# A change to a kernel

A Trainium2 kernel in raw Bass. Each change is traced through the code before it is run; then its result is given, and at the end why.

## The inputs

From the reference program:

~~~python
kernel_name = 'mk_dlrm_tower_d1_rec_r8_f699b3'
~~~

The reference program's inputs, by name, type and shape:

~~~text
dense_ctx: float32 [2048, 16]
ids: int32 [2048, 27]
tbl_0: float32 [125000, 128]
tbl_1: float32 [12500, 128]
tbl_2: float32 [12500, 128]
tbl_3: float32 [1000, 128]
tbl_4: float32 [12500, 128]
tbl_5: float32 [1000, 128]
tbl_6: float32 [12500, 128]
tbl_7: float32 [1000, 128]
tbl_8: float32 [1000, 128]
tbl_9: float32 [12500, 128]
tbl_10: float32 [1250, 128]
tbl_11: float32 [1000, 128]
tbl_12: float32 [12500, 128]
tbl_13: float32 [1000, 128]
tbl_14: float32 [1000, 128]
tbl_15: float32 [1000, 128]
tbl_16: float32 [1250, 128]
tbl_17: float32 [12500, 128]
tbl_18: float32 [1250, 128]
tbl_19: float32 [12500, 128]
tbl_20: float32 [12500, 128]
tbl_21: float32 [1250, 128]
tbl_22: float32 [1000, 128]
tbl_23: float32 [1000, 128]
tbl_24: float32 [1000, 128]
tbl_25: float32 [1000, 128]
tbl_26: float32 [1000, 128]
W_top1: float32 [367, 512]
b_top1: float32 [512]
W_top2: float32 [512, 256]
b_top2: float32 [256]
W_top3: float32 [256, 1]
~~~

## The kernel

This version passes the check below.

~~~python
from contextlib import ExitStack
import numpy as np
import concourse.bass as bass
from concourse import mybir
F32 = mybir.dt.float32
F32R = mybir.dt.float32r
I32 = mybir.dt.int32
ALU = mybir.AluOpType
ACT = mybir.ActivationFunctionType
P = 128
BATCH = 2048
NF = 27
DIM = 128
DENSE = 16
HID1, HID2 = 512, 256
M1, M2 = HID1 // P, HID2 // P
TILES = 2
PAIR = TILES * P
PAIRS = BATCH // PAIR
LAST = PAIRS - 1
VOCAB_ONEHOT = 1000
ROWS = 125
ROWS_PER = VOCAB_ONEHOT // ROWS
ONEHOT = [3, 5, 7, 8, 11, 13, 14, 15, 22, 23, 26]
GATHERED = [f for f in range(NF) if f not in ONEHOT]
NG, NO = len(GATHERED), len(ONEHOT)
SLOT_FEATURE = GATHERED + ONEHOT
ONEHOT_RING = 3
SETS = [list(range(NO // 2)), list(range(NO // 2, NO))]
HELD = max(len(features) for features in SETS)
LOOKUPS = [(0, 0, 2), (1, 0, 1), (1, 1, 2), (0, 2, 2), (1, 3, 2), (0, 4, 2), (1, 5, 2), (0, 6, 2), (1, 7, 1)]
IDS_SLOTS = 5
EMB_BANKS = 3
TURNS_A_BANK = 4
TURN_BANKS = -(-NG // TURNS_A_BANK)
def list_lookups():
    out, pieces = [], 0
    for group, p0, pairs in LOOKUPS:
        for k in SETS[group]:
            out.append((p0, k, p0, pairs, pieces))
            pieces += pairs
    return out
LOOKUP_LIST = list_lookups()
def list_banks():
    out = []
    for p in range(PAIRS):
        looks = [("look", i) for i, lookup in enumerate(LOOKUP_LIST) if lookup[0] == p]
        turns = [[("turn", p * TILES + t, n) for n in range(TURN_BANKS)] for t in range(TILES)]
        cut = len(looks) * 3 // 5
        end = len(looks) - 1 if p == 0 else len(looks)
        out += looks[:cut] + turns[0] + looks[cut:end] + turns[1] + looks[end:]
    return out
BANK_LIST = list_banks()
BANK_INDEX = {bank: i for i, bank in enumerate(BANK_LIST)}
HALVES, ABREAST = 2, 2
QUARTERS = HALVES * ABREAST
GROUPS = P // QUARTERS
GRAM_COLS = ABREAST * NF
HALF_ROWS = P // HALVES
GRAM_PART = HALF_ROWS + GRAM_COLS
GROUPS_A_BANK = 8
GRAM_BANKS = 2
TILE_GRAMS = GROUPS // GROUPS_A_BANK
PAIR_GRAMS = TILES * TILE_GRAMS
RUN = TILES * GROUPS
SHIFTS = 14
FIRSTS = NF - 1
STEP_FIRSTS = (9, 9, 8)
STEPS = len(STEP_FIRSTS)
DENSE_PART = 0
DENSE_AT = 32
STORE_ROWS = 32
PAD = STORE_ROWS - NF
DRAM_ROWS = NF + 2 * PAD
MLP_CHUNKS = M1 + TILES
LAST_CHUNKS = M1 + 1
STAGES = 4
NQ = P
QUAD = 1
DENSE_COLUMN = (STEPS - 1) * P + DENSE_PART
def product_place(first, shift):
    step = min(first // STEP_FIRSTS[0], STEPS - 1)
    place = (shift - 1) * STEP_FIRSTS[step] + first - step * STEP_FIRSTS[0]
    if step == STEPS - 1:
        place += DENSE
    return step, place
def folded_pairs():
    seen, out = set(), []
    for first in range(FIRSTS):
        for shift in range(1, SHIFTS + 1):
            row, other = divmod(first * NF + first + shift, NF)
            pair = frozenset((row, other))
            if pair in seen:
                continue
            seen.add(pair)
            step, place = product_place(first, shift)
            slot = row if place >= row else row - NF
            out.append((step * P + place - slot, slot, other))
    assert len(out) == NF * (NF - 1) // 2
    return out
def build(nc, dense_t, ids_rows, ids_onehot, gathered_tables, onehot_tables, w1, w2, w3, b1, b2, out):
    with ExitStack() as ctx:
        def sb(name, shape, dt=F32):
            return ctx.enter_context(nc.sbuf_tensor(name, shape, dt))
        def sem(name):
            return ctx.enter_context(nc.semaphore(name))
        def bank(name):
            return ctx.enter_context(nc.psum_tensor(name, [P, 512], F32))
        idx = sb("idx", [P, PAIRS, TILES * NG], I32)
        ids_b = sb("ids_b", [P, IDS_SLOTS, TILES * PAIR], I32)
        rows = sb("rows", [P, TILES, NG, DIM])
        emb = sb("emb", [P, TILES, P, NF])
        gram = sb("gram", [P, ABREAST, NF, RUN])
        z = sb("z", [P, STEPS, PAIR])
        table_hi = sb("table_hi", [P, NO, ROWS_PER, DIM], F32R)
        table_lo = sb("table_lo", [P, NO, ROWS_PER, DIM], F32R)
        onehot = sb("onehot", [P, ONEHOT_RING, ROWS_PER * PAIR], F32R)
        ident = sb("ident", [P, P])
        w1_sb = sb("w1_sb", [P, STEPS, HID1])
        w2_sb = sb("w2_sb", [P, M1, HID2])
        columns = sb("columns", [P, M2 + M1 + M2])
        w3_sb = columns[:, 0:M2]
        b1_sb = columns[:, M2:M2 + M1]
        b2_sb = columns[:, M2 + M1:]
        rows23 = sb("rows23", [P, 2, HID2])
        b2_row, w3_row = rows23[:, 0, :], rows23[:, 1, :]
        dense = sb("dense", [P, 2, PAIR])
        held = sb("held", [P, HELD, PAIR])
        h1 = sb("h1", [P, M1, PAIR])
        y = sb("y", [P, 2, TILES])
        row_id_i = z[:, STEPS - 1, 0:ROWS_PER].bitcast(I32)
        products = nc.dram_tensor("products", (2, DRAM_ROWS, NF, QUARTERS, RUN), F32)
        last_products = nc.dram_tensor("last_products", (TILES, DRAM_ROWS, NF, QUARTERS, GROUPS), F32)
        part = ROWS_PER * DIM
        gram_flat = gram[:, :, :, :].rearrange("p s j g -> p (s j g)")
        stages = [gram_flat[0:ROWS, k * part:(k + 1) * part] for k in range(STAGES - 1)]
        stages.append(h1[0:ROWS, :, :].rearrange("p m b -> p (m b)"))
        first_ids_i = rows23[0:NO, :, :].rearrange("k p b -> k (p b)").bitcast(I32)
        first_ids = z[0:NO, 0:2, :].rearrange("k p b -> k (p b)")
        emb_ps = [bank(f"emb_ps{i}") for i in range(EMB_BANKS)]
        gram_ps = [bank(f"gram_ps{i}") for i in range(GRAM_BANKS)]
        mlp_ps = [bank(f"mlp_ps{i}") for i in range(2)]
        row_id = bank("row_id")
        spread_ps = mlp_ps
        HALF_TABLE = part // GRAM_BANKS
        idx_loaded = [sem(f"idx_loaded{i}") for i in range(2)]
        ids_first = sem("ids_first")
        ids_first_f = sem("ids_first_f")
        ids_spread = sem("ids_spread")
        ids_loaded = [sem(f"ids_loaded{i}") for i in range(IDS_SLOTS)]
        table_loaded = [sem(f"table_loaded{i}") for i in range(NO)]
        weights_loaded = sem("weights_loaded")
        dense_loaded = [sem(f"dense_loaded{i}") for i in range(2)]
        dense_placed = sem("dense_placed")
        held_taken = sem("held_taken")
        held_placed = sem("held_placed")
        gathered = [[sem(f"gathered{t}_{i}") for i in range(TURN_BANKS)] for t in range(TILES)]
        ident_steps = sem("ident_steps")
        table_rounded = sem("table_rounded")
        table_shown = sem("table_shown")
        table_split = sem("table_split")
        numbered = sem("numbered")
        onehot_ready = sem("onehot_ready")
        onehot_read = sem("onehot_read")
        turned = sem("turned")
        emb_taken = sem("emb_taken")
        gram_full = sem("gram_full")
        gram_taken = sem("gram_taken")
        products_out = sem("products_out")
        z_loaded = sem("z_loaded")
        last_z_loaded = [sem(f"last_z_loaded{t}") for t in range(TILES)]
        last_products_out = [sem(f"last_products_out{t}") for t in range(TILES)]
        mlp_full = sem("mlp_full")
        mlp_taken = sem("mlp_taken")
        columns_loaded = sem("columns_loaded")
        rows_spread = sem("rows_spread")
        rows_placed = sem("rows_placed")
        biased = sem("biased")
        scored = sem("scored")
        y_stored = [sem(f"y_stored{i}") for i in range(2)]
        Z_LOADS = STEPS
        TABLE_PARTS = ((0, 120), (120, ROWS))
        def step_places(step):
            first = DENSE if step == STEPS - 1 else 0
            return first, first + STEP_FIRSTS[step] * SHIFTS
        def stored_rows(q):
            half, s = divmod(q, ABREAST)
            row = half * HALF_ROWS + s * NF
            pad = PAD if q == QUARTERS - 1 else 0
            return row - pad, row - pad + STORE_ROWS, PAD - pad
        def turn_bank(n):
            return n * TURNS_A_BANK, min(TURNS_A_BANK, NG - n * TURNS_A_BANK)
        def turns_before(p, t, n=0):
            return (p * TILES + t) * TURN_BANKS + n
        def pieces_by(i):
            return LOOKUP_LIST[i][4] + LOOKUP_LIST[i][3]
        def tile_end(p, t):
            last = BANK_INDEX[("turn", p * TILES + t, TURN_BANKS - 1)]
            looks = [BANK_INDEX[("look", i)] for i, lookup in enumerate(LOOKUP_LIST) if lookup[0] == p]
            return max([last] + looks) + 1
        def store_position(engine, t, q):
            row, end, to = stored_rows(q)
            engine.dma_start(last_products[t, to:to + STORE_ROWS, :, q, :],
                             gram[row:end, q % ABREAST, :, t * GROUPS:(t + 1) * GROUPS]
                             ).then_inc(last_products_out[t], 16)
        block = ctx.enter_context(nc.Block())
        @block.sync
        def _(sp):
            def load_ids(i):
                _, k, p0, pairs, _ = LOOKUP_LIST[i]
                if i - NO >= IDS_SLOTS:
                    sp.wait_ge(onehot_ready, pieces_by(i - IDS_SLOTS))
                slot = (i - NO) % IDS_SLOTS
                width = pairs * PAIR
                sp.dma_start(ids_b[:, slot, 0:width], ids_onehot[k:k + 1, p0 * PAIR:p0 * PAIR + width]
                             .rearrange("k b -> (k b)").partition_broadcast(P)).then_inc(ids_loaded[slot], 16)
            def lookups_of(p):
                return [i for i, lookup in enumerate(LOOKUP_LIST) if lookup[0] == p]
            def load_dense(p):
                if p >= 2:
                    sp.wait_ge(dense_placed, p - 1)
                sp.dma_start(dense[DENSE_AT:DENSE_AT + DENSE, p % 2, :], dense_t[:, p * PAIR:(p + 1) * PAIR]
                             ).then_inc(dense_loaded[p % 2], 16)
            def load_table(n):
                if n >= STAGES:
                    sp.wait_ge(table_split, (n - STAGES + 1) * GRAM_BANKS)
                table = onehot_tables[n].rearrange("(p j) d -> p (j d)", j=ROWS_PER)
                for p0, p1 in TABLE_PARTS:
                    sp.dma_start(stages[n % STAGES][p0:p1, :], table[p0:p1, :]).then_inc(table_loaded[n], 16)
            def store_products(p):
                sp.wait_ge(gram_taken, (p + 1) * PAIR_GRAMS)
                for q in range(QUARTERS):
                    row, end, to = stored_rows(q)
                    sp.dma_start(products[p % 2, to:to + STORE_ROWS, :, q, :], gram[row:end, q % ABREAST, :, :]
                                 ).then_inc(products_out, 16)
            def entries(p, step):
                first = step * STEP_FIRSTS[0]
                offset = ((p % 2 * DRAM_ROWS + PAD) * NF + first * (NF + 1) + 1) * PAIR
                return bass.AP(products, offset, [[PAIR, SHIFTS], [(NF + 1) * PAIR, STEP_FIRSTS[step]], [1, PAIR]])
            def store_tile(t):
                sp.wait_ge(gram_taken, LAST * PAIR_GRAMS + (t + 1) * TILE_GRAMS)
                for q in range(QUARTERS if t == 0 else QUARTERS // 2):
                    store_position(sp, t, q)
            def tile_entries(t, step):
                first = step * STEP_FIRSTS[0]
                offset = ((t * DRAM_ROWS + PAD) * NF + first * (NF + 1) + 1) * P
                return bass.AP(last_products, offset, [[P, SHIFTS], [(NF + 1) * P, STEP_FIRSTS[step]], [1, P]])
            def load_tile_z(t):
                sp.wait_ge(mlp_full, (LAST - 1) * MLP_CHUNKS + M1)
                sp.wait_ge(last_products_out[t], QUARTERS * 16)
                c0 = t * P
                for step in range(STEPS):
                    first, end = step_places(step)
                    sp.dma_start(z[first:end, step, c0:c0 + P], tile_entries(t, step)).then_inc(last_z_loaded[t], 16)
            def load_z(p):
                if p > 0:
                    sp.wait_ge(mlp_full, (p - 1) * MLP_CHUNKS + M1)
                sp.wait_ge(products_out, (p + 1) * QUARTERS * 16)
                for step in range(STEPS):
                    first, end = step_places(step)
                    sp.dma_start(z[first:end, step, :], entries(p, step)).then_inc(z_loaded, 16)
            def store_y(p):
                sp.wait_ge(scored, (p + 1) * TILES)
                sp.dma_start(out[p * PAIR:(p + 1) * PAIR, :].rearrange("(s t) o -> s (t o)", t=TILES), y[:, p % 2, :]
                             ).then_inc(y_stored[p % 2], 16)
            def store_tile_y(t):
                sp.wait_ge(scored, LAST * TILES + t + 1)
                first = LAST * PAIR + t * P
                sp.dma_start(out[first:first + P, :], y[:, LAST % 2, t:t + 1]).then_inc(y_stored[LAST % 2], 16)
            sp.dma_start(idx[:, 0, :], ids_rows[0, :, :]).then_inc(idx_loaded[0], 16)
            sp.dma_start(first_ids_i, ids_onehot[:, 0:2 * PAIR]).then_inc(ids_first, 16)
            for n in range(NO):
                load_table(n)
                if n == STAGES - 1:
                    for dst, src in ((w3_sb, w3), (b1_sb, b1), (b2_sb, b2)):
                        sp.dma_start(dst, src).then_inc(columns_loaded, 16)
            sp.dma_start(idx[:, 1:PAIRS, :], ids_rows[1:PAIRS, :, :].rearrange("a p f -> p a f")
                         ).then_inc(idx_loaded[1], 16)
            for dst, src in ((w1_sb[:], w1), (w2_sb[:], w2)):
                sp.dma_start(dst, src).then_inc(weights_loaded, 16)
            load_dense(0)
            load_dense(1)
            for i in lookups_of(1)[:IDS_SLOTS]:
                load_ids(i)
            for p in range(PAIRS):
                if p > 0:
                    for i in lookups_of(p)[IDS_SLOTS:]:
                        load_ids(i)
                    store_products(p - 1)
                    load_z(p - 1)
                    if p + 1 < PAIRS:
                        load_dense(p + 1)
                if 0 < p < LAST:
                    for i in lookups_of(p + 1)[:IDS_SLOTS]:
                        load_ids(i)
                if 0 < p < PAIRS - 1:
                    store_y(p - 1)
            store_tile(0)
            load_tile_z(0)
            store_y(LAST - 1)
            store_tile(1)
            load_tile_z(1)
            for t in range(TILES):
                store_tile_y(t)
            for par in range(2):
                sp.wait_ge(y_stored[par], 16 * (PAIRS // 2 + (TILES - 1 if par == LAST % 2 else 0)))
        @block.gpsimd
        def _(pool):
            nc.gpsimd.memset(ident[:], 0.0).then_inc(ident_steps, 1)
            nc.gpsimd.iota(row_id_i[:], pattern=[[1, ROWS_PER]], base=0,
                           channel_multiplier=ROWS_PER).then_inc(ident_steps, 1)
            pool.wait_ge(ident_steps, 2)
            nc.gpsimd.affine_select(out=ident[:], in_=ident[:], compare_op=ALU.not_equal, fill=1.0,
                                    base=0, pattern=[[-1, P]], channel_multiplier=1).then_inc(ident_steps, 1)
            def lookups_done(p, n):
                looks = [i for i, lookup in enumerate(LOOKUP_LIST) if lookup[0] == p]
                pool.wait_ge(onehot_read, pieces_by(looks[:n][-1] if n else looks[-1]))
            def keep_back(p, t, f):
                n = f // TURNS_A_BANK
                if p > 0 and f % TURNS_A_BANK == 0:
                    pool.wait_ge(turned, turns_before(p - 1, t, n + 1))
                if p == 0:
                    if (t, f) == (0, 12):
                        lookups_done(0, 1)
                    elif (t, f) == (1, 0):
                        lookups_done(0, 2)
                    elif (t, f) == (1, 8):
                        lookups_done(0, 3)
                elif p == 1:
                    if (t, f) == (0, 8):
                        lookups_done(0, NO - 2)
                    elif (t, f) == (1, 0):
                        pool.wait_ge(gram_full, TILE_GRAMS)
                    elif (t, f) == (1, 8):
                        lookups_done(1, 2)
                elif t == 0:
                    chunk = (p - 2) * MLP_CHUNKS
                    grams = (p - 1) * PAIR_GRAMS
                    if f == 0:
                        lookups_done(p - 1, 0)
                    elif f == 2:
                        pool.wait_ge(mlp_full, chunk + M1 // 2)
                    elif f == 4:
                        pool.wait_ge(mlp_full, chunk + M1)
                    elif f == 6:
                        pool.wait_ge(turned, turns_before(p, 0))
                    elif f == 8:
                        pool.wait_ge(mlp_full, chunk + M1 + TILES)
                    elif f == 10:
                        pool.wait_ge(gram_full, grams + TILE_GRAMS // 2)
                    elif f == 12:
                        pool.wait_ge(gram_full, grams + TILE_GRAMS)
                    elif f == 14:
                        pool.wait_ge(gram_full, grams + TILE_GRAMS + TILE_GRAMS // 2)
                elif f == 0:
                    pool.wait_ge(gram_full, p * PAIR_GRAMS)
                elif f == 4:
                    lookups_done(p, 1)
                elif f == 6:
                    lookups_done(p, 2)
                elif f == 8:
                    lookups_done(p, 3)
                elif f == 10:
                    pool.wait_ge(turned, turns_before(p, 1))
                elif f == 12:
                    lookups_done(p, 4)
                elif f == 14:
                    lookups_done(p, 5)
            for p in range(PAIRS):
                if p < 2:
                    pool.wait_ge(idx_loaded[p], 16)
                for t in range(TILES):
                    for n in range(TURN_BANKS):
                        first, size = turn_bank(n)
                        for f in range(first, first + size):
                            if f % 2 == 0:
                                keep_back(p, t, f)
                            col = t * NG + f
                            pool.indirect_dma_start(
                                out=rows[:, t, f, :], out_offset=None, in_=gathered_tables[f],
                                in_offset=bass.IndirectOffsetOnAxis(ap=idx[:, p, col:col + 1], axis=0),
                            ).then_inc(gathered[t][n], 16)
        @block.tensor
        def _(pe):
            def free_emb_bank(bank):
                b = BANK_INDEX[bank]
                if b >= EMB_BANKS:
                    pe.wait_ge(emb_taken, b - EMB_BANKS + 1)
                return emb_ps[b % EMB_BANKS]
            def look_up(i):
                _, k, p0, pairs, piece = LOOKUP_LIST[i]
                ps = free_emb_bank(("look", i))
                if i < NO:
                    pe.wait_ge(table_split, (k + 1) * GRAM_BANKS)
                chunks = ROWS_PER // pairs
                width = pairs * PAIR
                for part in range(pairs):
                    pe.wait_ge(onehot_ready, piece + part + 1)
                    columns = onehot[0:ROWS, (piece + part) % ONEHOT_RING, :].rearrange("p (j b) -> p j b", b=width)
                    for c in range(chunks):
                        j = part * chunks + c
                        nc.tensor.matmul(ps[:, 0:width], table_hi[0:ROWS, k, j, :], columns[:, c, :],
                                         start=j == 0, stop=False)
                        last = nc.tensor.matmul(ps[:, 0:width], table_lo[0:ROWS, k, j, :], columns[:, c, :],
                                                start=False, stop=j == ROWS_PER - 1)
                    last.then_inc(onehot_read, 1)
            def turn(p, t):
                for n in range(TURN_BANKS):
                    ps = free_emb_bank(("turn", p * TILES + t, n))
                    first, size = turn_bank(n)
                    pe.wait_ge(gathered[t][n], (p + 1) * 16 * size)
                    for f in range(size):
                        last = nc.tensor.transpose(ps[:, f * P:(f + 1) * P], rows[:, t, first + f, :], ident[:])
                    last.then_inc(turned, 1)
            def gram_products(p, t):
                pe.wait_ge(emb_taken, tile_end(p, t))
                for i in range(TILE_GRAMS):
                    a = p * PAIR_GRAMS + t * TILE_GRAMS + i
                    if a >= GRAM_BANKS:
                        pe.wait_ge(gram_taken, a - GRAM_BANKS + 1)
                    ps = gram_ps[a % GRAM_BANKS]
                    for b in range(GROUPS_A_BANK):
                        group = i * GROUPS_A_BANK + b
                        for half in range(HALVES):
                            first = group * QUARTERS + half * ABREAST
                            samples = emb[:, t, first:first + ABREAST, :].rearrange("d s f -> d (s f)")
                            last = nc.tensor.matmul(
                                ps[half * HALF_ROWS:half * HALF_ROWS + GRAM_COLS, b * GRAM_COLS:(b + 1) * GRAM_COLS],
                                samples, samples, start=True, stop=True)
                    last.then_inc(gram_full, 1)
            def layer1(p, t0, c0, c1):
                pe.wait_ge(dense_placed, p + 1)
                for m in range(M1):
                    if m >= 2:
                        pe.wait_ge(mlp_taken, (p + t0) * M1 + m - 1)
                    elif p + t0 > 0:
                        pe.wait_ge(scored, p * TILES + 1 if t0 else (p - 1) * TILES + m + 1)
                    ps = mlp_ps[m % 2]
                    for s in range(STEPS):
                        k = P if s == STEPS - 1 else STEP_FIRSTS[s] * SHIFTS
                        last = nc.tensor.matmul(ps[:, 0:c1 - c0], w1_sb[0:k, s, m * P:(m + 1) * P], z[0:k, s, c0:c1],
                                                start=s == 0, stop=s == STEPS - 1)
                    last.then_inc(mlp_full, 1)
            def layer2(p, t0, t1):
                pe.wait_ge(mlp_taken, (p + t0) * M1 + M1)
                for t in range(t0, t1):
                    for k in range(M1):
                        last = nc.tensor.matmul(mlp_ps[t][:, 0:HID2], h1[:, k, t * P:(t + 1) * P], w2_sb[:, k, :],
                                                start=k == 0, stop=k == M1 - 1)
                    last.then_inc(mlp_full, 1)
            def spread_rows():
                pe.wait_ge(columns_loaded, 3 * 16)
                for n, column in enumerate((b2_sb, w3_sb)):
                    for m in range(M2):
                        c0 = n * HID2 + m * P
                        last = nc.tensor.matmul(mlp_ps[0][:, c0:c0 + P], column[:, m:m + 1].broadcast_to([P, P]),
                                                ident[:], start=True, stop=True)
                last.then_inc(rows_spread, 1)
            def spread_ids(k):
                width = LOOKUP_LIST[k][3] * PAIR
                nc.tensor.matmul(spread_ps[k % len(spread_ps)][0:ROWS, 0:width],
                                 ident[0:NO, k:k + 1].broadcast_to([NO, ROWS]), first_ids[:, 0:width],
                                 start=True, stop=True).then_inc(ids_spread, 1)
            pe.wait_ge(ident_steps, 3)
            pe.wait_ge(ids_first_f, 1)
            for k in range(len(spread_ps)):
                spread_ids(k)
            for p in range(PAIRS):
                looks = [i for i, lookup in enumerate(LOOKUP_LIST) if lookup[0] == p]
                for i in looks:
                    if i == looks[len(looks) * 3 // 5]:
                        turn(p, 0)
                    if p == 0 and i == looks[-1]:
                        turn(p, 1)
                    look_up(i)
                    if i + len(spread_ps) < NO:
                        spread_ids(i + len(spread_ps))
                if p == LAST:
                    gram_products(p, 0)
                if p > 0:
                    if p == 1:
                        pe.wait_ge(weights_loaded, 2 * 16)
                        pe.wait_ge(rows_placed, 1)
                    pe.wait_ge(z_loaded, p * Z_LOADS * 16)
                    layer1(p - 1, 0, 0, PAIR)
                if 0 < p < LAST:
                    turn(p, 1)
                if p > 0:
                    layer2(p - 1, 0, TILES)
                else:
                    spread_rows()
                if p < LAST:
                    gram_products(p, 0)
                if p == LAST:
                    turn(p, 1)
                gram_products(p, 1)
            for t in range(TILES):
                pe.wait_ge(last_z_loaded[t], Z_LOADS * 16)
                layer1(LAST, t, t * P, (t + 1) * P)
                layer2(LAST, t, t + 1)
        @block.vector
        def _(dve):
            def make_onehot(i, part):
                _, k, p0, pairs, piece = LOOKUP_LIST[i]
                width = pairs * PAIR
                chunks = ROWS_PER // pairs
                if i < NO:
                    dve.wait_ge(ids_spread, k + 1)
                    ids, row = spread_ps[k % len(spread_ps)][0:ROWS, 0:width], row_id_i
                else:
                    slot = (i - NO) % IDS_SLOTS
                    dve.wait_ge(ids_loaded[slot], ((i - NO) // IDS_SLOTS + 1) * 16)
                    ids, row = ids_b[0:ROWS, slot, 0:width], row_id
                seq = piece + part
                if seq >= ONEHOT_RING:
                    dve.wait_ge(onehot_read, seq - ONEHOT_RING + 1)
                operands = [ids.unsqueeze(1).broadcast_to([ROWS, chunks, width]),
                            row[0:ROWS, part * chunks:(part + 1) * chunks].unsqueeze(2).broadcast_to(
                                [ROWS, chunks, width])]
                if i < NO:
                    operands.reverse()
                nc.vector.tensor_tensor(
                    onehot[0:ROWS, seq % ONEHOT_RING, :].rearrange("p (j b) -> p j b", b=width),
                    *operands, ALU.is_equal).then_inc(onehot_ready, 1)
            dve.wait_ge(ids_first, 16)
            nc.vector.tensor_copy(first_ids, first_ids_i).then_inc(ids_first_f, 1)
            dve.wait_ge(ident_steps, 2)
            nc.vector.tensor_copy(row_id[:, 0:ROWS_PER], row_id_i[:]).then_inc(numbered, 1)
            dve.wait_ge(numbered, 1)
            for n in range(NO):
                make_onehot(n, 0)
                dve.wait_ge(table_loaded[n], 16 * len(TABLE_PARTS))
                for i in range(GRAM_BANKS):
                    dve.wait_ge(table_shown, n * GRAM_BANKS + i + 1)
                    c0 = i * HALF_TABLE
                    nc.vector.tensor_tensor(
                        table_lo[0:ROWS, n, :, :].rearrange("p j d -> p (j d)")[:, c0:c0 + HALF_TABLE],
                        stages[n % STAGES][:, c0:c0 + HALF_TABLE], gram_ps[i][0:ROWS, 0:HALF_TABLE],
                        ALU.subtract).then_inc(table_split, 1)
                for part in range(1, LOOKUP_LIST[n][3]):
                    make_onehot(n, part)
            def score(p, t):
                n = p * TILES + t
                chunk = LAST * MLP_CHUNKS + t * LAST_CHUNKS if p == LAST else p * MLP_CHUNKS + t
                dve.wait_ge(mlp_full, chunk + M1 + 1)
                ps = mlp_ps[t][:, 0:HID2]
                nc.vector.tensor_tensor(ps, ps, b2_row, ALU.add).then_inc(biased, 1)
                dve.wait_ge(biased, n + 1)
                if p >= 2:
                    dve.wait_ge(y_stored[p % 2], p // 2 * 16)
                nc.vector.scalar_tensor_tensor(ps, ps, 0.0, w3_row, ALU.max, ALU.mult,
                                               accum_out=y[:, p % 2, t:t + 1]).then_inc(scored, 1)
            dve.wait_ge(rows_placed, 1)
            for p in range(1, PAIRS):
                pieces = [(i, part) for i, lookup in enumerate(LOOKUP_LIST) if lookup[0] == p
                          for part in range(lookup[3])]
                for i, part in pieces[:ONEHOT_RING]:
                    make_onehot(i, part)
                if p >= 2:
                    for t in range(TILES):
                        score(p - 2, t)
                for i, part in pieces[ONEHOT_RING:]:
                    make_onehot(i, part)
            for p in (LAST - 1, LAST):
                for t in range(TILES):
                    score(p, t)
        @block.scalar
        def _(act):
            def round_table(n):
                act.wait_ge(table_loaded[n], 16 * len(TABLE_PARTS))
                rounded = table_hi[0:ROWS, n, :, :].rearrange("p j d -> p (j d)")
                nc.scalar.copy(rounded, stages[n % STAGES]).then_inc(table_rounded, 1)
            def show_table(n):
                rounded = table_hi[0:ROWS, n, :, :].rearrange("p j d -> p (j d)")
                act.wait_ge(table_rounded, n + 1)
                for i in range(GRAM_BANKS):
                    if n > 0:
                        act.wait_ge(table_split, (n - 1) * GRAM_BANKS + i + 1)
                    c0 = i * HALF_TABLE
                    nc.scalar.copy(gram_ps[i][0:ROWS, 0:HALF_TABLE], rounded[:, c0:c0 + HALF_TABLE].bitcast(F32)
                                   ).then_inc(table_shown, 1)
            def take_lookup(i):
                _, k, _, pairs, _ = LOOKUP_LIST[i]
                act.wait_ge(onehot_read, pieces_by(i))
                ps = emb_ps[BANK_INDEX[("look", i)] % EMB_BANKS]
                if pairs == 2:
                    nc.scalar.copy(held[:, k if k < len(SETS[0]) else k - len(SETS[0]), :], ps[:, PAIR:2 * PAIR]).then_inc(held_taken, 1)
                nc.scalar.copy(emb[:, :, :, NG + k], ps[:, 0:PAIR].rearrange("d (t b) -> d t b", t=TILES)
                               ).then_inc(emb_taken, 1)
            def place_held(p):
                for n, (group, p0, pairs) in enumerate(LOOKUPS):
                    if p0 == p - 1 and pairs == 2:
                        act.wait_ge(held_taken, sum((pairs - 1) * len(SETS[g]) for g, _, pairs in LOOKUPS[:n + 1]))
                        slot, size = NG + SETS[group][0], len(SETS[group])
                        nc.scalar.copy(emb[:, :, :, slot:slot + size].rearrange("d t b f -> d (t b) f"),
                                       held[:, 0:size, :].rearrange("d f b -> d b f")).then_inc(held_placed, 1)
                        act.wait_ge(held_placed, sum(pairs - 1 for _, _, pairs in LOOKUPS[:n + 1]))
            def take_turned(p, t):
                for n in range(TURN_BANKS):
                    act.wait_ge(turned, turns_before(p, t, n + 1))
                    first, size = turn_bank(n)
                    ps = emb_ps[BANK_INDEX[("turn", p * TILES + t, n)] % EMB_BANKS]
                    nc.scalar.copy(emb[:, t, :, first:first + size],
                                   ps[:, 0:size * P].rearrange("d (f b) -> d b f", f=size)).then_inc(emb_taken, 1)
            def take_gram(p, t):
                if t == 0 and p > 0:
                    act.wait_ge(products_out, p * QUARTERS * 16)
                for i in range(TILE_GRAMS):
                    a = p * PAIR_GRAMS + t * TILE_GRAMS + i
                    act.wait_ge(gram_full, a + 1)
                    g0 = t * GROUPS + i * GROUPS_A_BANK
                    nc.scalar.copy(
                        gram[0:GRAM_PART, :, :, g0:g0 + GROUPS_A_BANK].rearrange("r s j g -> r (s j) g"),
                        gram_ps[a % GRAM_BANKS][0:GRAM_PART, 0:GROUPS_A_BANK * GRAM_COLS].rearrange(
                            "r (g c) -> r c g", c=GRAM_COLS)).then_inc(gram_taken, 1)
            def take_layer1(chunk, c0, c1):
                for m in range(M1):
                    act.wait_ge(mlp_full, chunk + m + 1)
                    columns_in = mlp_ps[m % 2][:, 0:c1 - c0]
                    if c1 - c0 == PAIR:
                        samples = columns_in.rearrange("p (r t g) -> p t g r", r=QUARTERS // TILES, t=TILES)
                        placed = h1[:, m, :].rearrange("p (t g r) -> p t g r", t=TILES, r=QUARTERS // TILES)
                    else:
                        samples = columns_in.rearrange("p (q g) -> p g q", q=QUARTERS)
                        placed = h1[:, m, c0:c1].rearrange("p (g q) -> p g q", q=QUARTERS)
                    nc.scalar.activation(placed, samples, ACT.Relu, bias=b1_sb[:, m:m + 1]).then_inc(mlp_taken, 1)
            def place_dense(p):
                act.wait_ge(dense_loaded[p % 2], (p // 2 + 1) * 16)
                spans = [(0, PAIR)] if p < LAST else [(t * P, (t + 1) * P) for t in range(TILES)]
                for c0, c1 in spans:
                    last = nc.scalar.copy(
                        z[DENSE_PART:DENSE_PART + DENSE, STEPS - 1, c0:c1].rearrange("d (q g) -> d q g", q=QUARTERS),
                        dense[DENSE_AT:DENSE_AT + DENSE, p % 2, c0:c1].rearrange("d (g q) -> d q g", q=QUARTERS))
                last.then_inc(dense_placed, 1)
            ahead = EMB_BANKS + 1
            for n in range(ahead):
                round_table(n)
                if n < 2:
                    show_table(n)
            for p in range(PAIRS):
                place_held(p)
                looks = [i for i, lookup in enumerate(LOOKUP_LIST) if lookup[0] == p]
                for i in looks:
                    if i == looks[len(looks) * 3 // 5]:
                        take_turned(p, 0)
                    if p == 0 and i == looks[-1]:
                        take_turned(p, 1)
                    take_lookup(i)
                    if i + 2 < NO:
                        show_table(i + 2)
                    if i + ahead < NO:
                        round_table(i + ahead)
                if p == LAST:
                    take_gram(p, 0)
                chunk = (p - 1) * MLP_CHUNKS
                if p > 0:
                    take_layer1(chunk, 0, PAIR)
                place_dense(p)
                if 0 < p < LAST:
                    take_turned(p, 1)
                if p == 0:
                    act.wait_ge(rows_spread, 1)
                    nc.scalar.copy(rows23[:, :, :].rearrange("p n h -> p (n h)"), mlp_ps[0][:, :]
                                   ).then_inc(rows_placed, 1)
                if p == 0:
                    act.wait_ge(table_split, NO * GRAM_BANKS)
                if p < LAST:
                    take_gram(p, 0)
                if p == LAST:
                    take_turned(p, 1)
                take_gram(p, 1)
            act.wait_ge(gram_taken, PAIRS * PAIR_GRAMS)
            for q in range(QUARTERS // 2, QUARTERS):
                store_position(act, TILES - 1, q)
            for t in range(TILES):
                take_layer1(LAST * MLP_CHUNKS + t * LAST_CHUNKS, t * P, (t + 1) * P)
def layer1_layout(w):
    laid = np.zeros((STEPS, P, HID1), w.dtype)
    for c, row, other in folded_pairs():
        i, j = sorted((SLOT_FEATURE[row], SLOT_FEATURE[other]))
        n = i * NF - i * (i + 1) // 2 + (j - i - 1)
        laid[c // NQ, (c % NQ) * QUAD + row] = w[n]
    q = DENSE_COLUMN % NQ
    laid[DENSE_COLUMN // NQ, q * QUAD:q * QUAD + DENSE] = w[NF * (NF - 1) // 2:]
    return laid.transpose(1, 0, 2)
def kernel(**inputs):
    import concourse.bacc as bacc
    from concourse.bass_utils import run_bass_kernel_spmd
    a = {k: np.asarray(v) for k, v in inputs.items()}
    ids = a["ids"]
    nc = bacc.Bacc("TRN2", target_bir_lowering=False, num_devices=1)
    arrays = {}
    def dram(name, array):
        arrays[name] = np.ascontiguousarray(array)
        return nc.dram_tensor(name, arrays[name].shape, mybir.dt.from_np(arrays[name].dtype),
                              kind="ExternalInput").ap()
    out = nc.dram_tensor("out", (BATCH, 1), F32, kind="ExternalOutput").ap()
    build(
        nc,
        dram("dense_t", a["dense_ctx"].T),
        dram("ids_rows", ids[:, GATHERED].reshape(PAIRS, TILES, P, NG).transpose(0, 2, 1, 3)
             .reshape(PAIRS, P, TILES * NG)),
        dram("ids_onehot", ids[:, ONEHOT].T),
        [dram(f"tbl_{f}_rows", a[f"tbl_{f}"]) for f in GATHERED],
        [dram(f"tbl_{f}_rows", a[f"tbl_{f}"]) for f in ONEHOT],
        dram("w1", layer1_layout(a["W_top1"])),
        dram("w2", a["W_top2"].reshape(M1, P, HID2).transpose(1, 0, 2)),
        dram("w3", a["W_top3"].reshape(M2, P).T),
        dram("b1", a["b_top1"].reshape(M1, P).T),
        dram("b2", a["b_top2"].reshape(M2, P).T),
        out,
    )
    r = run_bass_kernel_spmd(nc, [arrays], core_ids=[0])
    return r.results[0]["out"]
~~~

## The check

Each version is built for the chip and then run in the instruction-level simulator with its race detector on. The run must end, and the outputs must be finite and agree with the reference within bounds. A version can fail by a data race, a semaphore race, a deadlock, NaN or inf, wrong values, a read of memory that it has not written, or a refusal by the build. The simulator fills memory that was never written with NaN and refuses most reads of bytes that still belong to an earlier tile.

## Change 1, to the kernel above

~~~diff
--- before.py
+++ after.py
@@ -41,14 +41,20 @@
             pieces += pairs
     return out
 LOOKUP_LIST = list_lookups()
+def cycle_lookups(p):
+    return [i for i, lookup in enumerate(LOOKUP_LIST) if lookup[0] == p]
+def turns_ahead(p, at):
+    banks = [(t, n) for t in range(TILES if p == 0 else 1) for n in range(TURN_BANKS)]
+    n = at - (len(cycle_lookups(p)) - len(banks))
+    return banks[n:n + 1] if n >= 0 else []
 def list_banks():
     out = []
     for p in range(PAIRS):
-        looks = [("look", i) for i, lookup in enumerate(LOOKUP_LIST) if lookup[0] == p]
-        turns = [[("turn", p * TILES + t, n) for n in range(TURN_BANKS)] for t in range(TILES)]
-        cut = len(looks) * 3 // 5
-        end = len(looks) - 1 if p == 0 else len(looks)
-        out += looks[:cut] + turns[0] + looks[cut:end] + turns[1] + looks[end:]
+        for at, i in enumerate(cycle_lookups(p)):
+            out += [("turn", p * TILES + t, n) for t, n in turns_ahead(p, at)]
+            out.append(("look", i))
+        if p > 0:
+            out += [("turn", p * TILES + 1, n) for n in range(TURN_BANKS)]
     return out
 BANK_LIST = list_banks()
 BANK_INDEX = {bank: i for i, bank in enumerate(BANK_LIST)}
@@ -404,14 +410,13 @@
                         last = nc.tensor.matmul(ps[:, 0:width], table_lo[0:ROWS, k, j, :], columns[:, c, :],
                                                 start=False, stop=j == ROWS_PER - 1)
                     last.then_inc(onehot_read, 1)
-            def turn(p, t):
-                for n in range(TURN_BANKS):
-                    ps = free_emb_bank(("turn", p * TILES + t, n))
-                    first, size = turn_bank(n)
-                    pe.wait_ge(gathered[t][n], (p + 1) * 16 * size)
-                    for f in range(size):
-                        last = nc.tensor.transpose(ps[:, f * P:(f + 1) * P], rows[:, t, first + f, :], ident[:])
-                    last.then_inc(turned, 1)
+            def turn(p, t, n):
+                ps = free_emb_bank(("turn", p * TILES + t, n))
+                first, size = turn_bank(n)
+                pe.wait_ge(gathered[t][n], (p + 1) * 16 * size)
+                for f in range(size):
+                    last = nc.tensor.transpose(ps[:, f * P:(f + 1) * P], rows[:, t, first + f, :], ident[:])
+                last.then_inc(turned, 1)
             def gram_products(p, t):
                 pe.wait_ge(emb_taken, tile_end(p, t))
                 for i in range(TILE_GRAMS):
@@ -428,19 +433,18 @@
                                 ps[half * HALF_ROWS:half * HALF_ROWS + GRAM_COLS, b * GRAM_COLS:(b + 1) * GRAM_COLS],
                                 samples, samples, start=True, stop=True)
                     last.then_inc(gram_full, 1)
-            def layer1(p, t0, c0, c1):
+            def layer1(p, t0, m, c0, c1):
                 pe.wait_ge(dense_placed, p + 1)
-                for m in range(M1):
-                    if m >= 2:
-                        pe.wait_ge(mlp_taken, (p + t0) * M1 + m - 1)
-                    elif p + t0 > 0:
-                        pe.wait_ge(scored, p * TILES + 1 if t0 else (p - 1) * TILES + m + 1)
-                    ps = mlp_ps[m % 2]
-                    for s in range(STEPS):
-                        k = P if s == STEPS - 1 else STEP_FIRSTS[s] * SHIFTS
-                        last = nc.tensor.matmul(ps[:, 0:c1 - c0], w1_sb[0:k, s, m * P:(m + 1) * P], z[0:k, s, c0:c1],
-                                                start=s == 0, stop=s == STEPS - 1)
-                    last.then_inc(mlp_full, 1)
+                if m >= 2:
+                    pe.wait_ge(mlp_taken, (p + t0) * M1 + m - 1)
+                elif p + t0 > 0:
+                    pe.wait_ge(scored, p * TILES + 1 if t0 else (p - 1) * TILES + m + 1)
+                ps = mlp_ps[m % 2]
+                for s in range(STEPS):
+                    k = P if s == STEPS - 1 else STEP_FIRSTS[s] * SHIFTS
+                    last = nc.tensor.matmul(ps[:, 0:c1 - c0], w1_sb[0:k, s, m * P:(m + 1) * P], z[0:k, s, c0:c1],
+                                            start=s == 0, stop=s == STEPS - 1)
+                last.then_inc(mlp_full, 1)
             def layer2(p, t0, t1):
                 pe.wait_ge(mlp_taken, (p + t0) * M1 + M1)
                 for t in range(t0, t1):
@@ -466,12 +470,9 @@
             for k in range(len(spread_ps)):
                 spread_ids(k)
             for p in range(PAIRS):
-                looks = [i for i, lookup in enumerate(LOOKUP_LIST) if lookup[0] == p]
-                for i in looks:
-                    if i == looks[len(looks) * 3 // 5]:
-                        turn(p, 0)
-                    if p == 0 and i == looks[-1]:
-                        turn(p, 1)
+                for at, i in enumerate(cycle_lookups(p)):
+                    for t, n in turns_ahead(p, at):
+                        turn(p, t, n)
                     look_up(i)
                     if i + len(spread_ps) < NO:
                         spread_ids(i + len(spread_ps))
@@ -482,21 +483,23 @@
                         pe.wait_ge(weights_loaded, 2 * 16)
                         pe.wait_ge(rows_placed, 1)
                     pe.wait_ge(z_loaded, p * Z_LOADS * 16)
-                    layer1(p - 1, 0, 0, PAIR)
-                if 0 < p < LAST:
-                    turn(p, 1)
-                if p > 0:
-                    layer2(p - 1, 0, TILES)
-                else:
+                    for m in range(M1):
+                        layer1(p - 1, 0, m, 0, PAIR)
+                        if p < LAST or m < TURN_BANKS - 1:
+                            turn(p, 1, m)
+                if p == 0:
                     spread_rows()
                 if p < LAST:
                     gram_products(p, 0)
+                if p > 0:
+                    layer2(p - 1, 0, TILES)
                 if p == LAST:
-                    turn(p, 1)
+                    turn(p, 1, TURN_BANKS - 1)
                 gram_products(p, 1)
             for t in range(TILES):
                 pe.wait_ge(last_z_loaded[t], Z_LOADS * 16)
-                layer1(LAST, t, t * P, (t + 1) * P)
+                for m in range(M1):
+                    layer1(LAST, t, m, t * P, (t + 1) * P)
                 layer2(LAST, t, t + 1)
         @block.vector
         def _(dve):
@@ -595,13 +598,12 @@
                         nc.scalar.copy(emb[:, :, :, slot:slot + size].rearrange("d t b f -> d (t b) f"),
                                        held[:, 0:size, :].rearrange("d f b -> d b f")).then_inc(held_placed, 1)
                         act.wait_ge(held_placed, sum(pairs - 1 for _, _, pairs in LOOKUPS[:n + 1]))
-            def take_turned(p, t):
-                for n in range(TURN_BANKS):
-                    act.wait_ge(turned, turns_before(p, t, n + 1))
-                    first, size = turn_bank(n)
-                    ps = emb_ps[BANK_INDEX[("turn", p * TILES + t, n)] % EMB_BANKS]
-                    nc.scalar.copy(emb[:, t, :, first:first + size],
-                                   ps[:, 0:size * P].rearrange("d (f b) -> d b f", f=size)).then_inc(emb_taken, 1)
+            def take_turned(p, t, n):
+                act.wait_ge(turned, turns_before(p, t, n + 1))
+                first, size = turn_bank(n)
+                ps = emb_ps[BANK_INDEX[("turn", p * TILES + t, n)] % EMB_BANKS]
+                nc.scalar.copy(emb[:, t, :, first:first + size],
+                               ps[:, 0:size * P].rearrange("d (f b) -> d b f", f=size)).then_inc(emb_taken, 1)
             def take_gram(p, t):
                 if t == 0 and p > 0:
                     act.wait_ge(products_out, p * QUARTERS * 16)
@@ -613,17 +615,16 @@
                         gram[0:GRAM_PART, :, :, g0:g0 + GROUPS_A_BANK].rearrange("r s j g -> r (s j) g"),
                         gram_ps[a % GRAM_BANKS][0:GRAM_PART, 0:GROUPS_A_BANK * GRAM_COLS].rearrange(
                             "r (g c) -> r c g", c=GRAM_COLS)).then_inc(gram_taken, 1)
-            def take_layer1(chunk, c0, c1):
-                for m in range(M1):
-                    act.wait_ge(mlp_full, chunk + m + 1)
-                    columns_in = mlp_ps[m % 2][:, 0:c1 - c0]
-                    if c1 - c0 == PAIR:
-                        samples = columns_in.rearrange("p (r t g) -> p t g r", r=QUARTERS // TILES, t=TILES)
-                        placed = h1[:, m, :].rearrange("p (t g r) -> p t g r", t=TILES, r=QUARTERS // TILES)
-                    else:
-                        samples = columns_in.rearrange("p (q g) -> p g q", q=QUARTERS)
-                        placed = h1[:, m, c0:c1].rearrange("p (g q) -> p g q", q=QUARTERS)
-                    nc.scalar.activation(placed, samples, ACT.Relu, bias=b1_sb[:, m:m + 1]).then_inc(mlp_taken, 1)
+            def take_layer1(chunk, m, c0, c1):
+                act.wait_ge(mlp_full, chunk + m + 1)
+                columns_in = mlp_ps[m % 2][:, 0:c1 - c0]
+                if c1 - c0 == PAIR:
+                    samples = columns_in.rearrange("p (r t g) -> p t g r", r=QUARTERS // TILES, t=TILES)
+                    placed = h1[:, m, :].rearrange("p (t g r) -> p t g r", t=TILES, r=QUARTERS // TILES)
+                else:
+                    samples = columns_in.rearrange("p (q g) -> p g q", q=QUARTERS)
+                    placed = h1[:, m, c0:c1].rearrange("p (g q) -> p g q", q=QUARTERS)
+                nc.scalar.activation(placed, samples, ACT.Relu, bias=b1_sb[:, m:m + 1]).then_inc(mlp_taken, 1)
             def place_dense(p):
                 act.wait_ge(dense_loaded[p % 2], (p // 2 + 1) * 16)
                 spans = [(0, PAIR)] if p < LAST else [(t * P, (t + 1) * P) for t in range(TILES)]
@@ -639,12 +640,9 @@
                     show_table(n)
             for p in range(PAIRS):
                 place_held(p)
-                looks = [i for i, lookup in enumerate(LOOKUP_LIST) if lookup[0] == p]
-                for i in looks:
-                    if i == looks[len(looks) * 3 // 5]:
-                        take_turned(p, 0)
-                    if p == 0 and i == looks[-1]:
-                        take_turned(p, 1)
+                for at, i in enumerate(cycle_lookups(p)):
+                    for t, n in turns_ahead(p, at):
+                        take_turned(p, t, n)
                     take_lookup(i)
                     if i + 2 < NO:
                         show_table(i + 2)
@@ -654,10 +652,11 @@
                     take_gram(p, 0)
                 chunk = (p - 1) * MLP_CHUNKS
                 if p > 0:
-                    take_layer1(chunk, 0, PAIR)
+                    for m in range(M1):
+                        take_layer1(chunk, m, 0, PAIR)
+                        if p < LAST or m < TURN_BANKS - 1:
+                            take_turned(p, 1, m)
                 place_dense(p)
-                if 0 < p < LAST:
-                    take_turned(p, 1)
                 if p == 0:
                     act.wait_ge(rows_spread, 1)
                     nc.scalar.copy(rows23[:, :, :].rearrange("p n h -> p (n h)"), mlp_ps[0][:, :]
@@ -667,13 +666,14 @@
                 if p < LAST:
                     take_gram(p, 0)
                 if p == LAST:
-                    take_turned(p, 1)
+                    take_turned(p, 1, TURN_BANKS - 1)
                 take_gram(p, 1)
             act.wait_ge(gram_taken, PAIRS * PAIR_GRAMS)
             for q in range(QUARTERS // 2, QUARTERS):
                 store_position(act, TILES - 1, q)
             for t in range(TILES):
-                take_layer1(LAST * MLP_CHUNKS + t * LAST_CHUNKS, t * P, (t + 1) * P)
+                for m in range(M1):
+                    take_layer1(LAST * MLP_CHUNKS + t * LAST_CHUNKS, m, t * P, (t + 1) * P)
 def layer1_layout(w):
     laid = np.zeros((STEPS, P, HID1), w.dtype)
     for c, row, other in folded_pairs():
~~~

### Trace

1. The hunks in order.
- Module level: `cycle_lookups` and `turns_ahead` are new; `list_banks` gives a new order for `BANK_INDEX`, which maps banks to `emb_ps[b % 3]` and feeds `tile_end`.
- PE `turn(p, t, n)`: one bank per call; `emb_ps`, `gathered`, `turned`.
- PE `layer1(p, t0, m, c0, c1)`: one chunk per call; `mlp_ps[m % 2]`, `mlp_taken`, `scored`, `mlp_full`.
- PE cycle loop: turns sit between lookups and between layer1 chunks; `layer2(p - 1)` moves behind `gram_products(p, 0)` for p < LAST.
- PE tail: layer1 looped over m.
- ACT: `take_turned(p, t, n)`, `take_layer1(chunk, m, c0, c1)`, cycle loop and tail reshaped to match; `place_dense` now follows the t=1 turns for p < LAST.

2. Sizes: NO = 11, NG = 16, TURN_BANKS = 4, M1 = 4, MLP_CHUNKS = 6, TILE_GRAMS = 4, PAIR_GRAMS = 8, LAST = 7. Lookups per cycle are 11, 6, 5, 6, 5, 6, 5, 6.

3. Does `turns_ahead` yield every turn exactly once? For p=0 there are 8 banks and `n = at - 3`, so at=3..10 gives (0,0)..(1,3). With 6 lookups `n = at - 2` gives at=2..5; with 5, at=1..4. All four t=0 banks appear. The t=1 banks for p>0 are appended to the list in order n=0..3.

4. Does execution match `BANK_LIST`? PE cycle 0 runs L0 L1 L2 T00 L3 T01 L4 and so on to T13 L10, indices 0..18. Middle cycle 3 runs two lookups, four turn/lookup pairs, then `turn(p, 1, m)` for m=0..3. In cycle 7, `m < TURN_BANKS - 1` gives m=0..2 and `turn(p, 1, TURN_BANKS - 1)` gives the fourth, with no lookup between. ACT uses the same loops. `emb_taken` therefore counts list positions, and `pe.wait_ge(emb_taken, b - EMB_BANKS + 1)` names the prior user of the slot. For b=17, bank 2, it waits for 15, which is the take of index 14, also bank 2. Bank reuse closes.

5. Is `emb` complete before the gram matmuls? `tile_end(0, 0)` is 19, covering L10 and all turns. `tile_end(p, 0)` for p>0 is the last lookup plus one; T(p,0,3) directly precedes that lookup. `tile_end(p, 1)` for p>0 is T(p,1,3) plus one. Held columns are copied by `place_held` and ended by `act.wait_ge(held_placed, ...)` before any take of that cycle. Can ACT overwrite `emb` under a running gram? Cycle p's first write follows `take_gram(p - 1, 1)`, which waited on `gram_full` for the whole previous pair. In cycle 7 tile 1 is written while PE reads tile 0, which is disjoint.

6. Can the chunk interleaving lock PE and ACT? PE issues layer1 m0, T(p,1,0), m1, T(p,1,1), m2. For m2 it waits `mlp_taken >= (p-1)*4 + 1`. ACT has then only needed m0's `mlp_full`, which precedes it. ACT's next take is T(p,1,0), already issued by PE, and so on. T(p,1,3) needs the take of T(p,1,0), which ACT performs before chunk m1. Each wait points to earlier work in a shared order.

7. Can the gathers starve a turn moved earlier? Pool's t=0 waits for p>=2 reach `mlp_full >= (p-2)*6 + 6` and `gram_full >= 8(p-1) + 6`, both produced in PE cycle p-1. The f=6 wait, `turned >= 8p`, is also met there. So T(p,0,0), now as early as at=1, needs nothing of its own cycle. In cycle 0, f=12 needs L0 and (1,0) needs the second lookup, (1,8) the third; T00 follows all three. Before T(p,1,·), Pool needs `lookups_done(p, 5)` and `turned >= 8p + 4`, both met by the end of the lookup loop. For p=1, (0,8) needs the ninth lookup of cycle 0 and (1,0) needs `gram_full >= 4`; both are in cycle 0.

8. Are `rows` overwritten too soon? Pool waits `turns_before(p - 1, t, n + 1)` at each f divisible by 4. `turned` rises on the last transpose in the order (p, t, n), unchanged. The Trainium skill's TensorE page says matmuls start and complete in program order, so one increment on the last transpose covers the bank. The same wait keeps increments of two gather rounds from mixing in `gathered[t][n]`.

9. The late `layer2`: does gram(p,0) need something that layer2(p-1) releases? ACT's `take_gram(p, 0)` waits `products_out >= 64p`. SP's `store_products(p - 1)` needs `gram_taken >= 8p`, already given by cycle p-1. SP reaches it after `load_ids` of a sixth lookup, whose wait is for the first lookup of cycle p, inside the first three onehot pieces, before DVE's score. SP's previous `store_y(p - 2)` needs score(p-2), run in DVE loop p after its first three pieces, and layer2(p-2), done in PE cycle p-1. No arrow returns to layer2(p-1).

10. Does DVE close a ring? In loop p it scores p-2 between pieces, needing `mlp_full` up to layer2(p-2) in cycle p-1. That cycle's gram(p-1,0) depends on ACT and SP work that needs no onehot of p. At p=7, score(5) uses layer2(5) of cycle 6, before the lookups need further pieces. SP's `store_y(5)` comes after the ids of the first five lookups of cycle 7 and after `store_products(5)` and `load_z(5)`. It closes.

11. h1 and `mlp_ps` now live longer. Could ACT write h1 for pair p while layer2(p-1) still reads it? ACT waits `mlp_full >= 6p + 1`, beyond both layer2(p-1) increments, even in the tail with chunk 42. Could layer1(p) overwrite `mlp_ps` before scoring? m=0,1 wait `scored >= (p-1)*2 + m + 1`; m=2,3 wait for the chunk two back. `layer2(p - 1)` waits `mlp_taken >= 4p` for its pair, so no bank is written while ACT reads it. This matters because the Trainium skill's PSUM page makes simultaneous access by two engines to one bank and quadrant an error. Bank for bank these waits hold.

12. z: `place_dense(p)` writes rows 0..15 after ACT passed the `mlp_full` of m3, so layer1(p-1) has finished reading. `load_z(p)` waits `(p-1)*6 + 4`, still the last layer1 chunk since the order within `mlp_full` is 4 chunks then 2. `load_tile_z` waits 40, layer1(6)'s last, likewise.

13. Cycle 0 shared buffers: `spread_ids(i + 2)` follows `look_up(i)`, whose `onehot_ready` waits show DVE has read the ids. A turn precedes look_up and changes no wait. ACT's `show_table(i + 2)` sits behind one more take, which needs only a gather and a free bank. The first gram matmul follows look_up(10), which waited `table_split >= 22`, so `gram_ps` is free.

14. Accumulation: turns fall outside every start/stop group, and layer1's whole s loop stays in one call, in a bank distinct from `emb_ps`. Tail calls keep the arguments `(LAST, t, m, t*P, (t+1)*P)` and the matching ACT chunks. No operand shape changes.

15. Weighing: no fault was found. The riskiest new access is layer2(p-1) reading h1 after gram(p,0), closed by `act.wait_ge(mlp_full, chunk + m + 1)` in the next cycle; the riskiest order is the bank rotation, closed by identical loops in list, PE and ACT. The forecast is a pass.

Verdict before the run: it passes the check (chance of passing: 95 in 100).

### Result

The version passed the check. It also gave the right result on a Trainium2 chip.

## Why change 1 passed

A near version deadlocked:

~~~text
DeadlockException: Deadlock detected!
simulate(): machine quiescent with 41 timeline(s) still parked — deadlock:
  Core 0: ACT waits for PE, PE waits for ACT.
  Core 0: ACT is stuck at I-4450 (TensorCopy, kernel.py:662): rows_spread (Sem155) is 0 and must be >= 
~~~

From that version to this one:

~~~diff
--- before.py
+++ after.py
@@ -488,10 +488,10 @@
                         if p < LAST or m < TURN_BANKS - 1:
                             turn(p, 1, m)
+                if p == 0:
+                    spread_rows()
                 if p < LAST:
                     gram_products(p, 0)
                 if p > 0:
                     layer2(p - 1, 0, TILES)
-                else:
-                    spread_rows()
                 if p == LAST:
                     turn(p, 1, TURN_BANKS - 1)
~~~

The easiest place to break is cycle 0 on the tensor queue, where the change moves the `layer2` slot behind `gram_products(p, 0)`. The `else` branch of that slot used to hold `spread_rows()`. The change separates it as `if p == 0: spread_rows()` ahead of the grams.

ACT in cycle 0 runs `act.wait_ge(rows_spread, 1)` and the copy into `rows23` before `take_gram(0, 0)`. `gram_products(0, 0)` has four banks to fill but GRAM_BANKS is 2. At a = 2 it runs `pe.wait_ge(gram_taken, a - GRAM_BANKS + 1)`, which needs `gram_taken` at 1. Only ACT's `take_gram` gives that.

In the near version `spread_rows()` stood after those grams. ACT stopped on `rows_spread (Sem155) is 0`, as the message prints. The tensor engine was likely held at `gram_taken`: the message says "PE waits for ACT" without naming its instruction. That closes the ring.

`layer2(p - 1)` may move because no ACT wait ahead of `take_gram(p, 0)` needs its result. The rule comes from the code: the producer's own work that a consumer waits for before it can unblock the producer must be issued before the producer blocks on that consumer. The near version differs only in these lines.

The trace in hindsight. One clause of step 5 is false, without effect on the outcome: in cycle 7 the turns into tile 1 are not written while PE reads tile 0, because ACT takes them after `take_gram(7, 0)`, which has waited for `gram_full` of all four tile 0 banks. The other steps hold. The outcome was reached without the deciding check. Step 9 asks whether `gram_products(p, 0)` needs something that `layer2(p - 1)` releases, but only for p > 0. No step mentions `spread_rows()` or `rows_spread`, and step 13 on cycle 0 covers `spread_ids`, `show_table` and `table_split` only. Step 1 also leaves out of its list that `spread_rows()` is split from the `layer2` slot and stays ahead of the grams. Steps 4, 6, 11 and 12 soundly close bank rotation, the PE and ACT interleaving, h1 with `mlp_ps`, and z. The pass settles steps 7 and 10 for the simulator, and the right result on the chip is reported separately. No step rested on left-out lines.

To carry over. When an if/else slot in one engine's loop is moved past a step that blocks on a second engine, check each branch separately, the first-trip branch included, against what that second engine waits for before it can unblock the step.
